# A change to a kernel

A Trainium2 kernel in raw Bass. Each change is traced through the code before it is run; then its result is given, and at the end why.

## The inputs

From the reference program:

~~~python
kernel_name = 'mk_gps_d1_gnn_r8_8e0326'
~~~

The reference program's inputs, by name, type and shape:

~~~text
x: float32 [384, 1024]
src: int32 [6528]
dst: int32 [6528]
edge_type_5: int32 [6528]
L0_gnn_edge_type_weights: float32 [4]
L0_gnn_wq: float32 [1024, 1024]
L0_gnn_bq: float32 [1024]
L0_gnn_wk: float32 [1024, 1024]
L0_gnn_bk: float32 [1024]
L0_gnn_wv: float32 [1024, 1024]
L0_gnn_bv: float32 [1024]
L0_gnn_wiq: float32 [1024, 1024]
L0_gnn_biq: float32 [1024]
L0_gnn_wik: float32 [1024, 1024]
L0_gnn_bik: float32 [1024]
L0_gnn_wiv: float32 [1024, 1024]
L0_gnn_biv: float32 [1024]
L0_gnn_wo: float32 [1024, 1024]
L0_gnn_bo: float32 [1024]
L0_mix_Wqkv: float32 [1024, 3072]
L0_mix_W1: float32 [64, 64]
L0_mix_b1: float32 [64]
L0_mix_W2: float32 [64, 1]
L0_mix_b2: float32 [1]
L0_mix_Wout: float32 [1024, 1024]
L0_mix_bout: float32 [1024]
L0_ffn_q_node_w: float32 [15, 1024]
L0_ffn_q_node_b: float32 [15]
L0_ffn_q_w1: float32 [16, 1024, 64]
L0_ffn_q_b1: float32 [16, 64]
L0_ffn_q_w2: float32 [16, 64, 1024]
L0_ffn_q_b2: float32 [16, 1024]
L0_ffn_k_node_w: float32 [15, 1024]
L0_ffn_k_node_b: float32 [15]
L0_ffn_k_w1: float32 [16, 1024, 64]
L0_ffn_k_b1: float32 [16, 64]
L0_ffn_k_w2: float32 [16, 64, 1024]
L0_ffn_k_b2: float32 [16, 1024]
L0_ffn_v_node_w: float32 [15, 1024]
L0_ffn_v_node_b: float32 [15]
L0_ffn_v_w1: float32 [16, 1024, 64]
L0_ffn_v_b1: float32 [16, 64]
L0_ffn_v_w2: float32 [16, 64, 1024]
L0_ffn_v_b2: float32 [16, 1024]
~~~

## The kernel

This version passes the check below. Parts that the changes do not touch are left out, as marked.

~~~python
from contextlib import ExitStack
import concourse.bass as bass
from concourse import mybir
F32 = mybir.dt.float32
F32R = mybir.dt.float32r
BF16 = mybir.dt.bfloat16
I32 = mybir.dt.int32
ALU = mybir.AluOpType
ACT = mybir.ActivationFunctionType
AX_X = mybir.AxisListType.X
P = 128
N = 384
D = 1024
NT = N // P
KT = D // P
MB = 256
GROUPS = D // MB
DH = 64
# ... lines 19 to 22 left out
EPS = 1e-5
BIG = 1e30
ATT_SCALE = DH ** -0.5
FFN_SCALE = D ** -0.5
# ... lines 27 to 29 left out
U_GNN = 6 * GROUPS
U_OUT = U_GNN + 3 * GROUPS
U_FFN = U_OUT + 2 * GROUPS
UNITS = U_FFN + 6 * GROUPS
U_K0, U_A0, U_Q0 = 0, 1, 2
def mix_v(g):
    return 3 + 6 * g
def chain_unit(u):
    return U_A0 if u == 0 else mix_v((u - 1) // 3) + (1, 2, 4)[(u - 1) % 3] if u < 10 else mix_v(3) + u - 9
# ... lines 39 to 45 stand in the diff
        self.base, self.it, self.step = base, it, step
    def __add__(self, k):
        return Index(self.base + k, self.it, self.step)
    def value(self, times=1, plus=0):
        fixed = self.base * times + plus
        return fixed if self.it is None else self.it * (self.step * times) + fixed
    def slot(self, k):
        assert self.step % k == 0
        return self.base % k
    def turn(self, k):
        assert self.step % k == 0
        return Index(self.base // k, self.it, self.step // k)
class Steps:
    def __init__(self, eng, sem):
        self.eng, self.sem, self.n, self.it, self.per = eng, sem, 0, None, 0
    def begin(self, it, per):
        self.base, self.it, self.per = self.n, it, per
    def end(self, turns):
        assert self.n - self.base == self.per, (self.n - self.base, self.per)
        self.n, self.it = self.base + self.per * turns, None
    def done(self, ins):
        self.n += 1
        ins.then_inc(self.sem, 1)
# ... lines 69 to 75 stand in the diff
T_GNN0 = 14 * GROUPS
def t_gnn(g, h, t):
    return Index(T_GNN0 + 12 * g.base + 3 * h + t, g.it, 12 * g.step)
T_FFN0 = T_GNN0 + 12 * GROUPS
# ... lines 80 to 87 left out
PV_NODE = PV_GNN0 + 4 * GROUPS
# ... lines 89 to 91 left out
S_FFN0 = 24 * GROUPS
# ... lines 93 to 98 left out
def program(nc, x, wstream, ecols, pp_in, table, w1m, w2m, bo, bout, nodes, b2, out):
    with ExitStack() as ctx:
# ... lines 101 to 109 left out
        def sem(name):
            return ctx.enter_context(nc.semaphore(name))
        ident = sb("ident", [P, P], F32)
        pp = sb("pp", [P, PP], F32)
        raw = sb("raw", [P, 2, KT * MB], F32)
        w_hi = [sb(f"w_hi{s}", [P, KT, MB], F32R) for s in range(2)]
        w_lo = [sb(f"w_lo{s}", [P, KT, MB], F32R) for s in range(2)]
        act3 = [P, KT, N]
        T_X, T_Q, T_K, T_V = 0, KT, 2 * KT, 3 * KT
# ... lines 119 to 125 stand in the diff
                [("hi_to_v", [P, T_V * N], F32), ("mask0", [P, NT, N], F32), ("diag", [P, 2, P], F32),
# ... lines 127 to 133 stand in the diff
                 ("b2_raw01", [LEAVES, 2, D], F32)],
                [("x_hi_place2", pad, F32), ("qf_hi", act3, F32R), ("kf_hi", act3, F32R), ("vf_hi", [P, NT, D], F32R),
                 ("x_lo_place2", pad, F32), ("qf_lo", act3, F32R), ("kf_lo", act3, F32R),
                 ("vf_lo", [P, NT, D], F32R)])
# ... lines 138 to 147 left out
        (nat,), (o_acc,), (h_hi,), (out_sb,) = region(
            "region_nat", 12, [("nat", [P, NT, D], F32)], [("o_acc", act3, F32)],
            [("h_hi", act3, F32R)],
            [("out_sb", [P, NT, D], F32)])
        (x_sb,), (p_ring, pT_hi, pT_lo), (x1, b2_raw2) = region(
            "region_x", 18, [("x_sb", [P, NT, D], F32)],
            [("p_ring", [P, PR, N], F32), ("pT_hi", [P, NT, N], F32R), ("pT_lo", [P, NT, N], F32R)],
            [("x1", [P, NT, D], F32), ("b2_raw2", [LEAVES, D], F32)])
        b2_raw = [b2_raw01[:, 0, :], b2_raw01[:, 1, :], b2_raw2]
        (mask8,), (w1_raw, w1_hi, w1_lo, hid, w2bd, row_e), (neg_leaf, nsel, h_tmp, dec, lev1, lev2, lev3, sel) = region(
            "region_mask", 7, [("mask8", [P, NT, N], F32)],
            [("w1_raw", [P, 3 * DH], F32), ("w1_hi", [P, 3 * DH], F32R), ("w1_lo", [P, 3 * DH], F32R), ("hid", [P, 2, N], F32),
             ("w2bd", [P, 2, HG], F32), ("row_e", [HG, N], F32)],
            [("neg_leaf", [P, D], BF16), ("nsel", [P, N], BF16), ("h_tmp", [P, N], F32),
             ("dec", [P, NT, 3, LEAVES], F32), ("lev1", [P, NT * 3, 2], F32), ("lev2", [P, NT * 3, 4], F32),
             ("lev3", [P, NT * 3, 8], F32), ("sel", [P, NT * 3, LEAVES], F32)])
        small = sb("small", [P, 160], F32)
        nbias, esum, rsum = small[:, 0:PR], small[:, PR:2 * PR], small[:, 2 * PR:3 * PR]
        alpha, nalpha = small[:, 18:30], small[:, 30:42]
# ... lines 167 to 173 stand in the diff
        g_bank = [bank(f"g_bank{i}") for i in range(2)]
# ... lines 175 to 181 stand in the diff
        consts_ready = sem("consts_ready")
        w_hi_ready, w_lo_ready, w_lo_pool = sem("w_hi_ready"), sem("w_lo_ready"), sem("w_lo_pool")
        o_half = sem("o_half")
        g_full = sem("g_full")
        g_hi = sem("g_hi")
        g_free = sem("g_free")
        s_full = sem("s_full")
        e_in = sem("e_in")
        e_done = sem("e_done")
        p_ready = sem("p_ready")
        t_full, t_hi = sem("t_full"), sem("t_hi")
        t_free = sem("t_free")
        o_full = sem("o_full")
        o_free = sem("o_free")
# ... lines 196 to 201 stand in the diff
        split_done = sem("split_done")
        node_ready, node_hi_ready, sel_ready = sem("node_ready"), sem("node_hi_ready"), sem("sel_ready")
        sel_taken = sem("sel_taken")
# ... lines 205 to 211 stand in the diff
        def flat(a):
            return a.rearrange("p a b -> p (a b)")
        def next_bias(col, s, it):
            return Index(col + 2, it, 4) if s == 0 else Index(col + 4, it, C_ZERO - (col + 4))
# ... lines 216 to 222 stand in the diff
                if n - 2 in ON_POOL:
                    sp.wait_ge(w_lo_pool, lo_turn(n - 2) + 1)
                else:
                    sp.wait_ge(w_lo_ready, lo_turn(n - 2) + 1)
                sp.dma_start(raw[:, n % 2, :], wstream[n]).then_inc(raw_in[n % 2], 16)
            for t in range(NT):
                sp.wait_ge(out_ready, 2 * (t + 1))
                sp.dma_start(out[t * P:(t + 1) * P, :], out_sb[:, t, :]).then_inc(out_done, 16)
            sp.wait_ge(out_done, 16 * NT)
        @block.gpsimd
        def _(pool):
# ... lines 234 to 279 left out
            def split_lo(n):
                pool.wait_ge(w_hi_ready, n + 1)
                nc.gpsimd.tensor_tensor(flat(w_lo[n % 2][:, :, :]), raw[:, n % 2, :], flat(w_hi[n % 2][:, :, :]),
                                        ALU.subtract).then_inc(w_lo_pool, 1)
# ... lines 284 to 307 left out
            pool.wait_ge(g_full, fill_of(Index(U_GNN + 11)).value())
# ... lines 309 to 312 left out
            pool.wait_ge(g_full, fill_of(Index(U_OUT)).value())
            pool.dma_start(bo_b[:, :], bo.partition_broadcast(P)).then_inc(bias_in, 16)
            pool.dma_start(bout_b[:, :], bout.partition_broadcast(P)).then_inc(bias_in, 16)
            pool.dma_start(node_raw[:, :, :], nodes).then_inc(bias_in, 16)
            pool.dma_start(b2_raw01[:, :, :], b2[:, 0:2, :]).then_inc(x1_in, 16)
            pool.wait_ge(o_free, pv_gnn(Index(GROUPS - 1), HG - 1).value(1, 2))
            for t in range(NT):
# ... lines 320 to 332 stand in the diff
                                             base=0, pattern=[[1, D]], channel_multiplier=-DH))
            nc.gpsimd.affine_select(out=neg_leaf[:, :], in_=neg_leaf[:, :], compare_op=ALU.is_ge, fill=0.0,
                                    base=DH - 1, pattern=[[-1, D]], channel_multiplier=DH).then_inc(leaf_ready, 1)
            nc.gpsimd.memset(nsel[:, :], 0.0).then_inc(leaf_ready, 1)
        @block.scalar
        def _(act):
            own = Steps(act, act_step)
            act.dma_start(pp[:, :], pp_in).then_inc(small_in, 16)
            act.dma_start(ecol_i[:, :, :], ecols).then_inc(small_in, 16)
# ... lines 342 to 348 stand in the diff
                for m in tiles:
                    f = fill_of(n) + m
                    act.wait_ge(g_full, f.value(1, 1))
                    src = g_bank[m][:, 0:N]
                    dst = hi[:, bass.ds(tile.value(1, m), 1), :].rearrange("p a n -> p (a n)")
# ... lines 354 to 357 left out
                    ins.then_inc(g_hi, 1)
            low, high = slice(0, DH), slice(DH, P)
            def take_K(n, m, col):
                act.wait_ge(g_full, (fill_of(n) + m).value(1, 1))
                for a, r in enumerate((low, high)):
                    if col is None:
                        ins = nc.scalar.activation(k_st[r, m, a, :], g_bank[m][r, 0:N], ACT.Copy)
                    else:
                        ins = nc.scalar.activation(k_st[r, m, a, :], g_bank[m][r, 0:N], ACT.Identity,
                                                   bias=pp[r, col + m:col + m + 1])
                ins.then_inc(g_hi, 1)
            def take_Q(n, m, col):
                act.wait_ge(g_full, (fill_of(n) + m).value(1, 1))
                for to_own in (True, False):
                    for a, r in enumerate((low, high)):
# ... lines 373 to 375 left out
                        else:
                            ins = nc.scalar.activation(q_st[to, m, a, :], g_bank[m][r, 0:N], ACT.Identity,
                                                       bias=pp[r, col + m:col + m + 1])
                ins.then_inc(g_hi, 1)
            def take_V(n, half):
                act.wait_ge(g_full, (fill_of(n) + half).value(1, 1))
                t0, nt = (0, 2) if half == 0 else (2, 1)
                nc.scalar.activation(v_hi[:, t0:t0 + nt],
                                     g_bank[half][:, 0:nt * MB].rearrange("p (t h d) -> p t h d", h=HG, d=DH),
                                     ACT.Copy).then_inc(g_hi, 1)
            def take_N(n, half, hi, cols):
                act.wait_ge(g_full, (fill_of(n) + half).value(1, 1))
                t0, nt = (0, 2) if half == 0 else (2, 1)
                nc.scalar.activation(hi[:, t0:t0 + nt, cols],
# ... lines 390 to 401 stand in the diff
                    s = q.slot(PR)
                    act.wait_ge(e_in, q.value(1, 1))
                    tile = p_ring[:, s, :]
                    if kind == "gnn":
                        ins = nc.scalar.activation(tile, tile, ACT.Exp, bias=nbias[:, s:s + 1], scale=-1.0,
                                                   accum_out=esum[:, s:s + 1])
                    else:
                        c = HG * t + h
                        ins = nc.scalar.activation(tile, s_bank[q.slot(3)][:, 0:N], ACT.Exp, bias=nbias[:, s:s + 1],
                                                   scale=alpha[:, c:c + 1], accum_out=esum[:, s:s + 1])
                    ins.then_inc(e_done, 1)
            def take_pT(tile_of, tiles=range(NT)):
                for t in tiles:
                    f = tile_of(t)
                    act.wait_ge(t_full, f.value(1, 1))
                    nc.scalar.activation(pT_hi[:, :, t * P:(t + 1) * P],
                                         t_bank[f.slot(2)][:, 0:N].rearrange("p (m n) -> p m n", n=P),
                                         ACT.Copy).then_inc(t_hi, 1)
            def take_o(g, h, o):
                act.wait_ge(o_full, o.value(1, 1))
                to, far = ((low, high), (high, low))[h % 2]
                nc.scalar.activation(o_acc[to, 2 * g.base + h // 2, :], o_bank[far, 0:N], ACT.Copy).then_inc(o_half, 1)
            zero = Index(0)
            def hidden(g, m):
                act.wait_ge(o_full, pv_hid(g, m).value(1, 1))
                nc.scalar.activation(hid[:, m, :], o_bank[:, 0:N], ACT.Relu,
                                     bias=pp[:, C_MB1:C_MB1 + 1]).then_inc(o_free, 1)
            def tanh_row(g):
                act.wait_ge(t_full, t_mix(g, 0).value(1, 1))
                nc.scalar.activation(row_e[:, :], t_bank[0][0:HG, 0:N], ACT.Tanh, bias=halfb2[0:HG, :],
                                     scale=0.5).then_inc(t_hi, 1)
# ... lines 433 to 436 left out
            def take_alpha(g):
                act.wait_ge(t_full, t_mix(g, 1).value(1, 1))
                nc.scalar.activation(alpha, t_bank[1][:, 0:NT * HG], ACT.Copy).then_inc(t_hi, 1)
# ... lines 440 to 446 stand in the diff
            nc.scalar.activation(w1_hi[:, :], w1_raw[:, :], ACT.Copy).then_inc(w1_ready, 1)
            split_hi(Index(U_A0))
            act.wait_ge(soft_v, 1)
            nc.scalar.activation(wtmp, wtmp, ACT.Exp, scale=-1.0).then_inc(soft_a, 1)
            act.wait_ge(soft_v, 2)
# ... lines 452 to 517 left out
            for gi in range(GROUPS):
# ... lines 519 to 521 left out
                exps("gnn", g, 0)
                split_hi(n + 1)
                take_V(n, 0)
                exps("gnn", g, 1)
# ... lines 526 to 528 left out
                exps("gnn", g, 2)
# ... lines 530 to 532 left out
                exps("gnn", g, 3)
                if more:
                    act.wait_ge(s_full, s_of("gnn", g, 3, 2).value(1, 1))
# ... lines 536 to 540 left out
                if more:
                    take_Q(n + 2, 0, C_BIQ + 2 * (gi + 1))
                take_o(g, 2, pv_gnn(g, 2))
                take_pT(lambda t: t_gnn(g, 3, t))
# ... lines 545 to 559 stand in the diff
            def second_bias(f, n, cols):
                s = n.slot(2)
                nc.scalar.activation(b2_hi[s][:, :], b2_raw[f][:, cols], ACT.Copy).then_inc(b2_hi_ready, 1)
            act.wait_ge(x1_in, 80)
            for f in range(3):
                act.wait_ge(o_full, PV_SEL + f + 1)
                nc.scalar.activation(selT[:, :], o_bank[0:LEAVES, 0:N], ACT.Copy).then_inc(selT_ready, 1)
# ... lines 567 to 576 left out
            for u in range(GROUPS):
                n = Index(UNITS - GROUPS + u)
                cols = slice(u * MB, (u + 1) * MB)
# ... lines 580 to 584 left out
            for t in range(NT):
                q = S_FFN0 + t
                act.wait_ge(e_in, q + 1)
                nc.scalar.activation(pf_ring[:, t, :], s_bank[q % 3][:, 0:N], ACT.Exp, bias=nbias[:, t:t + 1],
                                     scale=FFN_SCALE, accum_out=esum[:, t:t + 1]).then_inc(e_done, 1)
            for t in range(NT):
                act.wait_ge(t_full, T_FFN0 + t + 1)
                nc.scalar.activation(pTf_hi[:, :, t * P:(t + 1) * P],
                                     t_bank[t % 2][:, 0:N].rearrange("p (m n) -> p m n", n=P),
                                     ACT.Copy).then_inc(t_hi, 1)
        @block.vector
        def _(dve):
            own = Steps(dve, dve_step)
            V = nc.vector
            for c, (s, k) in enumerate(((g_free, 2), (e_done, 3), (t_free, 2), (o_free, 1))):
                V.memset(small[:, 153 + c:154 + c], 0.0).then_inc(s, k)
            def split_lo(n):
                s = n.slot(2)
                dve.wait_ge(w_hi_ready, n.value(1, 1))
                V.tensor_tensor(flat(w_lo[s][:, :, :]), raw[:, s, :], flat(w_hi[s][:, :, :]), ALU.subtract) \
                 .then_inc(w_lo_ready, 1)
# ... lines 606 to 612 stand in the diff
                    g_hi_wait(f)
                    src = g_bank[m][:, 0:N]
                    at = bass.ds(tile.value(1, m), 1)
                    h2, l2 = (a[:, at, :].rearrange("p a n -> p (a n)") for a in (hi, lo))
# ... lines 617 to 621 left out
                    ins.then_inc(g_free, 1)
            def take_N(n, half, hi, lo, cols):
                g_hi_wait(fill_of(n) + half)
                t0, nt = (0, 2) if half == 0 else (2, 1)
                V.tensor_tensor(lo[:, t0:t0 + nt, cols], g_bank[half][:, 0:nt * MB].rearrange("p (t m) -> p t m", m=MB),
                                hi[:, t0:t0 + nt, cols], ALU.subtract).then_inc(g_free, 1)
            def take_V(n, half):
                g_hi_wait(fill_of(n) + half)
                t0, nt = (0, 2) if half == 0 else (2, 1)
# ... lines 631 to 633 left out
            def take_K(n, m, col):
# ... lines 635 to 642 left out
                ins.then_inc(g_free, 1)
            def take_Q(n, m, col):
                g_hi_wait(fill_of(n) + m)
                for a, r in enumerate((low, high)):
                    if col is None:
                        ins = V.tensor_tensor(q_lo[r, m, a, :], g_bank[m][r, 0:N], q_st[r, m, a, :], ALU.subtract)
                    else:
                        ins = V.scalar_tensor_tensor(q_lo[r, m, a, :], g_bank[m][r, 0:N], pp[r, col + m:col + m + 1],
                                                     q_st[r, m, a, :], ALU.add, ALU.subtract)
                ins.then_inc(g_free, 1)
            def join(g, h, o):
                dve.wait_ge(o_half, o_turn(o))
# ... lines 655 to 686 stand in the diff
                V.tensor_scalar(ring[:, slot, :], ring[:, slot, :], rsum[:, slot:slot + 1], None, ALU.mult) \
                 .then_inc(p_ready, 1)
            def maxima(kind, g, h, tiles=range(NT)):
                for t in tiles:
# ... lines 691 to 693 left out
                    src = s_bank[q.slot(3)][:, 0:N]
# ... lines 695 to 708 left out
            def take_pT(tile_of, tiles=range(NT)):
                for t in tiles:
                    f = tile_of(t)
                    dve.wait_ge(t_hi, f.value(1, 1))
                    cols = slice(t * P, (t + 1) * P)
# ... lines 714 to 725 left out
            def row_max(g):
                dve.wait_ge(t_hi, t_mix(g, 0).value(1, 1))
                V.reduce_max(rowneg[0:HG, :], row_e[:, :], AX_X).then_inc(t_free, 1)
                dve.wait_ge(t_free, t_mix(g, 0).value(1, 3))
                V.tensor_scalar(rowneg[0:HG, :], rowneg[0:HG, :], -0.5, None, ALU.mult).then_inc(row_v, 1)
# ... lines 731 to 735 left out
            def take_alpha(g):
                dve.wait_ge(t_hi, t_mix(g, 1).value(1, 1))
                V.tensor_scalar(nalpha, t_bank[1][:, 0:NT * HG], -1.0, None, ALU.mult).then_inc(t_free, 1)
                dve.wait_ge(t_free, t_mix(g, 1).value(1, 3))
            def take_chain(u, m):
                take_T(Index(chain_unit(u)), act_hi, act_lo, Index(T_Q + 2 * u), Index(C_BQKV + 2 * u), tiles=(m,))
            def keep_N(n, half):
                cols = slice((n.base - U_OUT) * MB, (n.base - U_OUT + 1) * MB)
                dve.wait_ge(g_full, (fill_of(n) + half).value(1, 1))
# ... lines 745 to 754 stand in the diff
            own.done(V.tensor_copy(flat(ecol[:, :, :]), flat(ecol_i[:, :, :])))
            V.scalar_tensor_tensor(ekey[:, :], ecol[:, 0, :], float(N), ecol[:, 1, :], ALU.mult, ALU.add) \
             .then_inc(key_ready, 1)
            dve.wait_ge(consts_ready, 3)
# ... lines 759 to 762 left out
            V.tensor_scalar(wtmp, wtmp, 1.0, None, ALU.add).then_inc(soft_v, 1)
# ... lines 764 to 767 left out
            V.tensor_scalar(w8, wtmp2, 1.0 / ATT_SCALE, None, ALU.mult).then_inc(soft_v, 1)
            dve.wait_ge(w1_ready, 1)
            V.tensor_tensor(w1_lo[:, :], w1_raw[:, :], w1_hi[:, :], ALU.subtract).then_inc(w1_ready, 1)
# ... lines 771 to 845 left out
            for gi in range(GROUPS):
# ... lines 847 to 881 left out
                take_pT(lambda t: t_gnn(g, 3, t))
                if more:
                    take_Q(n + 2, 1, C_BIQ + 2 * (gi + 1))
# ... lines 885 to 921 stand in the diff
                last = V.tensor_tensor(dd[:, t, :], o_bank[:, t * 48:(t + 1) * 48], pp[:, C_NB:C_NB + 48], ALU.add)
            last.then_inc(o_free, 1)
            dve.wait_ge(o_free, 1 + PV_NODE + 2)
# ... lines 925 to 937 left out
            def first_linear(f, n, tile):
                split_lo(n + 1)
                for m in range(2):
# ... lines 941 to 945 left out
                    at = bass.ds(tile.value(1, m), 1)
# ... lines 947 to 971 left out
            for u in range(GROUPS):
                n = Index(UNITS - GROUPS + u)
                cols = slice(u * MB, (u + 1) * MB)
# ... lines 975 to 985 left out
            for t in range(NT):
                dve.wait_ge(t_hi, T_FFN0 + t + 1)
                cols = slice(t * P, (t + 1) * P)
                V.tensor_tensor(pTf_lo[:, :, cols], t_bank[t % 2][:, 0:N].rearrange("p (m n) -> p m n", n=P),
                                pTf_hi[:, :, cols], ALU.subtract).then_inc(t_free, 1)
            for t in range(NT):
                for half in range(2):
                    cols = slice(half * 512, (half + 1) * 512)
# ... lines 994 to 997 left out
        def _(pe):
            mm = nc.tensor.matmul
# ... lines 1000 to 1004 left out
            def unit_ready(n):
                if n.it is None and n.base in ON_POOL:
                    pe.wait_ge(w_lo_pool, lo_turn(n.base) + 1)
                else:
                    pe.wait_ge(w_lo_ready, n.value(1, lo_turn(n.base) + 1 - n.base))
            def taken(f):
                pe.wait_ge(g_free, f.value(1, 2))
            def gemm_T(n, src_hi, src_lo, k0=0, tiles=(0, 1), after=None, halfway=None, at_start=None,
                       at_end=None, between=None):
                s = n.slot(2)
                for m in tiles:
# ... lines 1016 to 1020 left out
                    for k in range(KT):
                        w2 = (w_hi[s][:, k, c], w_lo[s][:, k, c])
                        at = k0 + k if isinstance(k0, int) else bass.ds(k0.value(1, k), 1)
                        x2 = [a[:, at, :] if isinstance(k0, int) else a[:, at, :].rearrange("p a n -> p (a n)")
# ... lines 1025 to 1039 left out
            def gemm_N(n, src_hi, src_lo, k0, half, after=None, halfway=None, at_end=None, between=None):
                s = n.slot(2)
                if half == 0:
                    unit_ready(n)
                pe.wait_ge(g_free, (fill_of(n) + half).value(1, 1))
                for t in ((0, 1), (2,))[half]:
                    out = g_bank[half][:, (t % 2) * MB:(t % 2) * MB + MB]
                    c = slice(t * P, (t + 1) * P)
                    for k in range(KT):
                        x2 = (src_hi[:, k0 + k, c], src_lo[:, k0 + k, c])
                        w2 = (w_hi[s][:, k, :], w_lo[s][:, k, :])
                        for a, b in ((0, 0), (0, 1), (1, 0)):
                            last = mm(out, x2[a], w2[b], start=k == 0 and a + b == 0,
                                      stop=not after and k == KT - 1 and a == 1)
                        if at_end and (k, t) == (KT - 2, 0):
                            at_end()
                        if halfway and (k, t) == ((KT - 1, 0), (KT // 2 - 1, 2))[half]:
                            halfway()
                        if between:
                            between(t, k)
# ... lines 1060 to 1079 stand in the diff
                    q = s_of(kind, g, h, t)
                    pe.wait_ge(e_done, q.value(1, 1))
                    c = slice(t * P, (t + 1) * P)
                    out = s_bank[q.slot(3)][:, 0:N]
                    mm(out, q_st[:, m, a, c], k_st[:, m, a, :], start=True, stop=False)
                    mm(out, q_lo[:, m, a, c], k_st[:, m, a, :], start=False, stop=True).then_inc(s_full, 1)
            def head_T(kind, g, h, tile_of, tiles):
                for t in tiles:
                    q, f = s_of(kind, g, h, t), tile_of(t)
                    pe.wait_ge(p_ready, q.value(1, 1))
                    pe.wait_ge(t_free, f.value(1, 1))
# ... lines 1091 to 1094 left out
            def head_out(h, last_tile, o):
                pe.wait_ge(t_free, last_tile.value(1, 3))
# ... lines 1097 to 1125 left out
            def hidden_layer(g, m):
                pe.wait_ge(o_free, pv_hid(g, m).value(1, 1))
# ... lines 1128 to 1131 left out
                last.then_inc(o_full, 1)
            def score_row(g):
                pe.wait_ge(o_free, pv_hid(g, 1).value(1, 2))
                pe.wait_ge(t_free, t_mix(g, 0).value(1, 1))
# ... lines 1136 to 1138 left out
            def weights_T(g):
                pe.wait_ge(row_v, g.value(2, 2))
                pe.wait_ge(t_free, t_mix(g, 1).value(1, 1))
                for t in range(NT):
                    last = mm(t_bank[1][:, t * HG:(t + 1) * HG], row_e[:, t * P:(t + 1) * P], ident[0:HG, 0:HG],
# ... lines 1144 to 1151 stand in the diff
                    key_tiles(((0, 6), (1, 2), (1, 6)).index((m, k)))
            def in_A(m, k):
                if (m, k) in ((0, 2), (0, 7), (1, 4)):
                    key_tiles(3 + ((0, 2), (0, 7), (1, 4)).index((m, k)))
# ... lines 1156 to 1222 left out
            for gi in range(GROUPS):
# ... lines 1224 to 1237 left out
                if gi == GROUPS - 1:
                    pe.wait_ge(split_done, GROUPS)
                rest_of_group("gnn", g, n, lambda h, t: t_gnn(g, h, t), lambda h: pv_gnn(g, h), next_tile)
            for u in (2, 3):
# ... lines 1242 to 1260 stand in the diff
                    for t in range(NT):
                        last = nc.tensor.transpose(o_bank[:, t * 48:(t + 1) * 48], h_tmp[0:48, t * P:(t + 1) * P],
                                                   ident[0:48, 0:48])
                    last.then_inc(o_full, 1)
                def leaf_tiles():
                    pe.wait_ge(sel_ready, 1)
                    pe.wait_ge(o_free, PV_SEL + f + 1)
# ... lines 1268 to 1270 left out
                    last.then_inc(o_full, 1)
                for u in range(GROUPS):
                    n = Index(U_FFN + 8 * f + u)
                    def leaf_mask(m, out):
                        if u == 0 and m == 0:
                            pe.wait_ge(o_free, PV_SEL + f + 2)
                        cols = slice(u * MB + m * P, u * MB + (m + 1) * P)
# ... lines 1278 to 1307 left out
            end = fill_of(Index(UNITS))
# ... lines 1309 to 1322 left out
            for t in range(NT):
                c = slice(t * P, (t + 1) * P)
                pe.wait_ge(t_free, T_FFN0 + t + 3)
                for half in range(2):
                    if t:
                        pe.wait_ge(out_ready, 2 * (t - 1) + half + 1)
                    cols = slice(half * 512, (half + 1) * 512)
                    product(g_bank[half][:, :], [((pTf_hi[:, m, c], pTf_lo[:, m, c]),
                                                  (vf_hi[:, m, cols], vf_lo[:, m, cols]))
                                                 for m in range(NT)]).then_inc(g_full, 1)
def kernel(**inputs):
    import numpy as np
    import concourse.bacc as bacc
    from concourse.bass_utils import run_bass_kernel_spmd
    def arr(name):
# ... lines 1338 to 1343 stand in the diff
        return [m[g] for g in range(GROUPS) for m in (k, q, v)]
    gnn = {k: arr("L0_gnn_" + k) for k in ("wq", "wk", "wv", "wiq", "wik", "wiv", "wo")}
    t = {k: units(w.T) for k, w in gnn.items()}
    wqkv = arr("L0_mix_Wqkv")
# ... lines 1348 to 1353 left out
        if g < GROUPS - 1:
            mix[mix_v(g) + 3], mix[mix_v(g) + 5] = mk[g + 1], mq[g + 1]
    for u, w in enumerate(list(t["wq"]) + list(t["wk"]) + list(t["wv"])):
# ... lines 1357 to 1363 stand in the diff
    assert wstream.shape == (UNITS, P, KT * MB)
    def wide(v):
        return np.broadcast_to(v.reshape(1, -1), (P, v.size))
    node_b = np.zeros((3, LEAVES), np.float32)
# ... lines 1368 to 1401 left out
~~~

## The check

Each version is built for the chip and then run in the instruction-level simulator with its race detector on. The run must end, and the outputs must be finite and agree with the reference within bounds. A version can fail by a data race, a semaphore race, a deadlock, NaN or inf, wrong values, a read of memory that it has not written, or a refusal by the build. The simulator fills memory that was never written with NaN and refuses most reads of bytes that still belong to an earlier tile.

## Change 1, to the kernel above

~~~diff
--- before.py
+++ after.py
@@ -39,7 +39,8 @@
 ON_POOL = (U_GNN + 4, U_GNN + 5, U_GNN + 7, U_GNN + 8, U_GNN + 10, U_GNN + 11, U_OUT + 1)
 def lo_turn(n):
     return sum((u in ON_POOL) == (n in ON_POOL) for u in range(n))
-LN_FILLS = KT
+LN_FILLS = 2 * NT
+WO_END = (1, 4, 5, 8)
 PRE = LN_FILLS
 class Index:
     def __init__(self, base, it=None, step=0):
@@ -69,7 +70,7 @@
         self.eng.wait_ge(self.sem, self.n if self.it is None else self.it * self.per + self.n)
 def fill_of(n):
     late = n.base >= U_FFN
-    return Index(2 * n.base + PRE + (LN_FILLS if late else 0), n.it, 2 * n.step)
+    return Index(2 * n.base + PRE + (LN_FILLS - 2 * GROUPS if late else 0), n.it, 2 * n.step)
 T_MIX0 = 0
 def t_mix(g, k):
     return Index(T_MIX0 + 14 * g.base + k, g.it, 14 * g.step)
@@ -119,7 +120,7 @@
         pad = [P, KT * N]
         edge_pad = [P, 28 * N + 32 * N - (24 * N + NT * N + 2 * P)]
         (act_hi, act_lo), (_, mask0, diag, _, ecol_i, ecol, ekey, edup, etmp, eidx, ew, tri, junk), \
-            (oTm_hi, oTg_hi, y_acc, node_raw, node_hi, node_lo, _, oTm_lo, oTg_lo, bo_b, bout_b, b2_raw01), \
+            (oTm_hi, oTg_hi, y_acc, _, node_raw, node_hi, node_lo, _, oTm_lo, oTg_lo, bo_b, bout_b, b2_raw01), \
             (_, qf_hi, kf_hi, vf_hi, _, qf_lo, kf_lo, vf_lo) = region(
                 "region_act", 96,
                 [("act_hi", [P, 4 * KT, N], F32R), ("act_lo", [P, 4 * KT, N], F32R)],
@@ -127,7 +128,7 @@
                  ("to_lo_end", edge_pad, F32), ("ecol_i", [P, 3, ET], I32), ("ecol", [P, 3, ET], F32),
                  ("ekey", [P, ET], F32), ("edup", [P, ET], F32), ("etmp", [P, ET], F32), ("eidx", [P, ET], I32),
                  ("ew", [P, ET], F32), ("tri", [P, P], F32), ("junk", [P, 4, P], BF16)],
-                [("oTm_hi", act3, F32R), ("oTg_hi", act3, F32R), ("y_acc", [P, NT, D], F32),
+                [("oTm_hi", act3, F32R), ("oTg_hi", act3, F32R), ("y_acc", [P, NT, 512], F32), ("rest_of_k_hi", [P, NT * 512], F32),
                  ("node_raw", [P, KT, 48], F32), ("node_hi", [P, KT, 48], F32R), ("node_lo", [P, KT, 48], F32R),
                  ("rest_of_v_hi", [P, KT * (N - 3 * 48)], F32),
                  ("oTm_lo", act3, F32R), ("oTg_lo", act3, F32R), ("bo_b", [P, D], F32), ("bout_b", [P, D], F32),
@@ -167,7 +168,7 @@
         rowneg, rowsum, rowinv, halfb2 = (small[:, c:c + 1] for c in range(42, 46))
         w8, wtmp, wtmp2 = small[:, 48:52], small[:, 52:56], small[:, 56:60]
         mv = small[:, 60:66].rearrange("p (t c) -> p t c", c=2)
-        ve, rec, rstd, ntmp = (small[:, 66 + 3 * i:69 + 3 * i] for i in range(4))
+        ve, nmr, rstd, ntmp = (small[:, 66 + 3 * i:69 + 3 * i] for i in range(4))
         stats = small[:, 80:152].rearrange("p (t c) -> p t c", t=NT)
         def bank(name):
             return ctx.enter_context(nc.psum_tensor(name, [P, 512], F32))
@@ -175,7 +176,8 @@
         s_bank = [bank(f"s_bank{i}") for i in range(3)]
         t_bank = [bank(f"t_bank{i}") for i in range(2)]
         o_bank = bank("o_bank")
-        x_in, small_in = sem("x_in"), sem("small_in")
+        wo_bank = [s_bank, [t_bank[0], t_bank[1], o_bank]]
+        x_in, small_in = [sem(f"x_in{t}") for t in range(NT)], sem("small_in")
         w1_in, x1_in, bias_in = sem("w1_in"), sem("x1_in"), sem("bias_in")
         table_set, table_in, edge_out = sem("table_set"), sem("table_in"), sem("edge_out")
         raw_in = [sem("raw_in0"), sem("raw_in1")]
@@ -196,6 +198,7 @@
         key_ready, key_full, key_free = sem("key_ready"), sem("key_full"), sem("key_free")
         soft_a, soft_v = sem("soft_a"), sem("soft_v")
         ln_v, ln_a = sem("ln_v"), sem("ln_a")
+        wo_full, ln_root = sem("wo_full"), sem("ln_root")
         half_ready = sem("half_ready")
         row_v, row_a_sem = sem("row_v"), sem("row_a_sem")
         w1_ready = sem("w1_ready")
@@ -205,7 +208,6 @@
         leaf_ready = sem("leaf_ready")
         selT_ready = sem("selT_ready")
         b2_hi_ready, b2_ready = sem("b2_hi_ready"), sem("b2_ready")
-        x1_ready = sem("x1_ready")
         out_ready, out_done = sem("out_ready"), sem("out_done")
         dve_step, act_step, pool_step = sem("dve_step"), sem("act_step"), sem("pool_step")
         block = ctx.enter_context(nc.Block())
@@ -216,7 +218,7 @@
         @block.sync
         def _(sp):
             for t in range(NT):
-                sp.dma_start(x_sb[:, t, :], x[t * P:(t + 1) * P, :]).then_inc(x_in, 16)
+                sp.dma_start(x_sb[:, t, :], x[t * P:(t + 1) * P, :]).then_inc(x_in[t], 16)
             for s in range(2):
                 sp.dma_start(raw[:, s, :], wstream[s]).then_inc(raw_in[s], 16)
             for n in range(2, UNITS):
@@ -320,13 +322,6 @@
                 pool.dma_start(x1[:, t, :], x[t * P:(t + 1) * P, :]).then_inc(x1_in, 16)
             pool.dma_start(b2_raw2[:, :], b2[:, 2, :]).then_inc(x1_in, 16)
             split_gnn(3)
-            pool.wait_ge(bias_in, 48)
-            own.done(nc.gpsimd.tensor_tensor(bo_b[:, :], bo_b[:, :], bout_b[:, :], ALU.add))
-            pool.wait_ge(x1_in, 80)
-            own.done(nc.gpsimd.tensor_tensor(x1[:, :, :], x1[:, :, :], bo_b[:, None, :].to_broadcast([P, NT, D]),
-                                             ALU.add))
-            pool.wait_ge(g_free, fill_of(Index(U_OUT + GROUPS)).value(1, 2))
-            nc.gpsimd.tensor_tensor(x1[:, :, :], x1[:, :, :], y_acc[:, :, :], ALU.add).then_inc(x1_ready, 1)
             pool.wait_ge(e_done, 3 + S_FFN0)
             own.done(nc.gpsimd.memset(neg_leaf[:, :], -BIG))
             own.done(nc.gpsimd.affine_select(out=neg_leaf[:, :], in_=neg_leaf[:, :], compare_op=ALU.is_ge, fill=0.0,
@@ -342,7 +337,9 @@
             def split_hi(n):
                 s = n.slot(2)
                 act.wait_ge(raw_in[s], n.turn(2).value(16, 16))
-                if not (n.it is None and n.base < 2):
+                if n.it is None and U_OUT + 6 <= n.base <= U_FFN:
+                    act.wait_ge(wo_full, WO_END[n.base - U_OUT - 6])
+                elif not (n.it is None and n.base < 2):
                     act.wait_ge(g_full, fill_of(n + -1).value())
                 nc.scalar.activation(flat(w_hi[s][:, :, :]), raw[:, s, :], ACT.Copy).then_inc(w_hi_ready, 1)
             def take_T(n, hi, tile, bias, func=ACT.Identity, tiles=(0, 1)):
@@ -390,12 +387,19 @@
                                      g_bank[half][:, 0:nt * MB].rearrange("p (t m) -> p t m", m=MB),
                                      ACT.Copy).then_inc(g_hi, 1)
             def take_norm(fill0):
-                for k in range(KT):
-                    act.wait_ge(g_full, fill0 + k + 1)
-                    nc.scalar.activation(act_hi[:, k, :], g_bank[k % 2][:, 0:N], ACT.Copy).then_inc(g_hi, 1)
-            def root(n):
-                act.wait_ge(ln_v, 2 * n + 1)
-                nc.scalar.activation(rstd, rec, ACT.Sqrt).then_inc(ln_a, 1)
+                for t in range(NT):
+                    for j in range(2):
+                        act.wait_ge(g_full, fill0 + 2 * t + j + 1)
+                        nc.scalar.activation(act_hi[:, 4 * j:4 * j + 4, t * P:(t + 1) * P],
+                                             g_bank[j][:, :].rearrange("p (k n) -> p k n", n=P),
+                                             ACT.Copy).then_inc(g_hi, 1)
+            def norm(src, n):
+                for t in range(NT):
+                    act.wait_ge(ln_v, 2 * (NT * n + t) + 1)
+                    nc.scalar.activation(rstd[:, t:t + 1], nmr[:, t:t + 1], ACT.Sqrt).then_inc(ln_root, 1)
+                    act.wait_ge(ln_v, 2 * (NT * n + t) + 2)
+                    nc.scalar.activation(nat[:, t, :], src[:, t, :], ACT.Identity, bias=nmr[:, t:t + 1],
+                                         scale=rstd[:, t:t + 1]).then_inc(ln_a, 1)
             def exps(kind, g, h, tiles=range(NT)):
                 for t in tiles:
                     q = s_of(kind, g, h, t)
@@ -440,7 +444,7 @@
                 act.wait_ge(t_hi, t_mix(g, 1).value(1, 1))
             def take_chain(u, m):
                 take_T(Index(chain_unit(u)), act_hi, Index(T_Q + 2 * u), Index(C_BQKV + 2 * u), tiles=(m,))
-            root(0)
+            norm(x_sb, 0)
             split_hi(Index(U_K0))
             take_norm(0)
             act.wait_ge(w1_in, 96)
@@ -545,15 +549,17 @@
                 if more:
                     take_Q(n + 2, 1, C_BIQ + 2 * (gi + 1))
                 take_o(g, 3, pv_gnn(g, 3))
+            split_hi(Index(U_OUT + 3))
+            split_hi(Index(U_OUT + 4))
             act.wait_ge(bias_in, 48)
             nc.scalar.activation(flat(node_hi[:, :, :]), flat(node_raw[:, :, :]), ACT.Copy).then_inc(node_hi_ready, 1)
-            with act.Fori(0, 3) as it:
-                for s in range(2):
-                    split_hi(Index(U_OUT + s + 3, it, 2))
-            root(1)
+            split_hi(Index(U_OUT + 5))
+            for n in range(U_OUT + 6, U_FFN + 1):
+                split_hi(Index(n))
+            norm(x1, 1)
             take_norm(fill_of(Index(U_FFN)).value() - LN_FILLS)
             act.wait_ge(o_full, PV_NODE + 1)
-            nc.scalar.activation(h_tmp[0:48, :], o_bank[0:48, 0:N], ACT.Copy).then_inc(o_free, 1)
+            nc.scalar.activation(h_tmp[0:48, :], s_bank[0][0:48, 0:N], ACT.Copy).then_inc(o_free, 1)
             def first_linear(f, n, tile):
                 split_hi(n + 1)
                 take_T(n, h_hi, tile, tile + (C_B1 + KT * f), func=ACT.Relu)
@@ -606,7 +612,7 @@
             low, high = slice(0, DH), slice(DH, P)
             def g_hi_wait(f):
                 late = f.base >= fill_of(Index(U_OUT)).value()
-                dve.wait_ge(g_hi, (f + (-4 * GROUPS if late else 0)).value(1, 1))
+                dve.wait_ge(g_hi, (f + (-2 * GROUPS if late else 0)).value(1, 1))
             def take_T(n, hi, lo, tile, bias, tiles=(0, 1)):
                 for m in tiles:
                     f = fill_of(n) + m
@@ -655,32 +661,26 @@
                 r = (low, high)[h % 2]
                 k = 2 * g.base + h // 2
                 V.tensor_tensor(o_acc[r, k, :], o_bank[r, 0:N], o_acc[r, k, :], ALU.add).then_inc(o_free, 1)
-            def norm(src, n):
-                chunks = 2 if n == 0 else GROUPS
-                if n == 0:
-                    for t in range(NT):
-                        for c in range(2):
-                            last = V.bn_stats(stats[:, t, 6 * c:6 * c + 6], src[:, t, c * 512:(c + 1) * 512])
-                    own.done(last)
-                for t in range(NT):
-                    last = V.bn_aggr(mv[:, t, :], stats[:, t, 0:6 * chunks])
+            def norm(src, n, t, chunks):
+                for c in chunks:
+                    last = V.bn_stats(stats[:, t, 6 * c:6 * c + 6], src[:, t, c * 512:(c + 1) * 512])
                 own.done(last)
-                own.done(V.tensor_scalar(ve, mv[:, :, 1], EPS, None, ALU.add))
-                V.reciprocal(rec, ve).then_inc(ln_v, 1)
-                dve.wait_ge(ln_a, n + 1)
-                own.done(V.tensor_tensor(ntmp, rstd, rstd, ALU.mult))
-                own.done(V.tensor_tensor(ntmp, ntmp, ve, ALU.mult))
-                own.done(V.tensor_scalar(ntmp, ntmp, -0.5, 1.5, ALU.mult, ALU.add))
-                own.done(V.tensor_tensor(rstd, rstd, ntmp, ALU.mult))
-                for t in range(NT):
-                    last = V.tensor_scalar(nat[:, t, :], src[:, t, :], mv[:, t, 0:1], rstd[:, t:t + 1],
-                                           ALU.subtract, ALU.mult)
-                last.then_inc(ln_v, 1)
-            def take_norm(fill0):
-                for k in range(KT):
-                    g_hi_wait(Index(fill0 + k))
-                    V.tensor_tensor(act_lo[:, k, :], g_bank[k % 2][:, 0:N], act_hi[:, k, :], ALU.subtract) \
-                     .then_inc(g_free, 1)
+                own.done(V.bn_aggr(mv[:, t, :], stats[:, t, 0:12]))
+                col = slice(t, t + 1)
+                own.done(V.tensor_scalar(ve[:, col], mv[:, t, 1:2], EPS, None, ALU.add))
+                V.reciprocal(nmr[:, col], ve[:, col]).then_inc(ln_v, 1)
+                dve.wait_ge(ln_root, NT * n + t + 1)
+                own.done(V.scalar_tensor_tensor(ntmp[:, col], rstd[:, col], ve[:, col], rstd[:, col], ALU.mult, ALU.mult))
+                own.done(V.tensor_scalar(ntmp[:, col], ntmp[:, col], -0.5, 1.5, ALU.mult, ALU.add))
+                own.done(V.tensor_tensor(rstd[:, col], rstd[:, col], ntmp[:, col], ALU.mult))
+                V.scalar_tensor_tensor(nmr[:, col], mv[:, t, 0:1], -1.0, rstd[:, col], ALU.mult, ALU.mult) \
+                 .then_inc(ln_v, 1)
+            def take_norm(fill0, t):
+                for j in range(2):
+                    g_hi_wait(Index(fill0 + 2 * t + j))
+                    at = act_lo[:, 4 * j:4 * j + 4, t * P:(t + 1) * P]
+                    V.tensor_tensor(at, g_bank[j][:, :].rearrange("p (k n) -> p k n", n=P),
+                                    act_hi[:, 4 * j:4 * j + 4, t * P:(t + 1) * P], ALU.subtract).then_inc(g_free, 1)
             def normalise(ring, q, slot):
                 dve.wait_ge(e_done, q.value(1, 4))
                 own.done(V.reciprocal(rsum[:, slot:slot + 1], esum[:, slot:slot + 1]))
@@ -745,10 +745,12 @@
                 t0, nt = (0, 2) if half == 0 else (2, 1)
                 V.tensor_copy(y_acc[:, t0:t0 + nt, cols],
                               g_bank[half][:, 0:nt * MB].rearrange("p (t m) -> p t m", m=MB)).then_inc(g_free, 1)
-            dve.wait_ge(x_in, 16 * NT)
-            norm(x_sb, 0)
+            for t in range(NT):
+                dve.wait_ge(x_in[t], 16)
+                norm(x_sb, 0, t, (0, 1))
+            for t in range(NT):
+                take_norm(0, t)
             split_lo(Index(U_K0))
-            take_norm(0)
             dve.wait_ge(small_in, 32)
             V.tensor_scalar(halfb2[0:HG, :], pp[0:HG, C_MB2:C_MB2 + 1], 0.5, None, ALU.mult).then_inc(half_ready, 1)
             V.scalar_tensor_tensor(wtmp, etw, -1.0, etw, ALU.mult, ALU.max).then_inc(soft_v, 1)
@@ -885,37 +887,46 @@
                 else:
                     keep_N(n + 2, 1)
             join(Index(GROUPS - 1), HG - 1, pv_gnn(Index(GROUPS - 1), HG - 1))
-            for u in range(2, GROUPS):
-                split_lo(Index(U_OUT + u + 1))
+            def add_N(n, u):
                 for half in range(2):
-                    keep_N(Index(U_OUT + u), half)
-            split_lo(Index(U_OUT + GROUPS + 1))
+                    dve.wait_ge(g_full, (fill_of(n) + half).value(1, 1))
+                    t0, nt = (0, 2) if half == 0 else (2, 1)
+                    at = x1[:, t0:t0 + nt, u * MB:(u + 1) * MB]
+                    V.tensor_tensor(at, at, g_bank[half][:, 0:nt * MB].rearrange("p (t m) -> p t m", m=MB),
+                                    ALU.add).then_inc(g_free, 1)
+                dve.wait_ge(g_free, (fill_of(n) + 1).value(1, 3))
+            def add_wo(c, t):
+                dve.wait_ge(wo_full, 2 + 4 * c + t)
+                at = x1[:, t, c * 512:(c + 1) * 512]
+                own.done(V.tensor_tensor(at, at, wo_bank[c][t][:, :], ALU.add))
+            def add_bias(row):
+                own.done(V.tensor_tensor(x1[:, :, :], x1[:, :, :], row[:, None, :].to_broadcast([P, NT, D]), ALU.add))
+            split_lo(Index(U_OUT + 3))
+            dve.wait_ge(bias_in, 48)
+            dve.wait_ge(x1_in, 80)
+            add_bias(bo_b)
+            add_N(Index(U_OUT + 2), 2)
+            split_lo(Index(U_OUT + 4))
+            add_bias(bout_b)
+            split_lo(Index(U_OUT + 5))
+            add_N(Index(U_OUT + 3), 3)
+            own.done(V.tensor_tensor(x1[:, :, 0:512], x1[:, :, 0:512], y_acc[:, :, :], ALU.add))
             dve.wait_ge(node_hi_ready, 1)
             V.tensor_tensor(flat(node_lo[:, :, :]), flat(node_raw[:, :, :]), flat(node_hi[:, :, :]), ALU.subtract) \
              .then_inc(node_ready, 1)
-            dve.wait_ge(x1_ready, 1)
-            def add_N(n, u, cols):
-                for half in range(2):
-                    dve.wait_ge(g_full, (fill_of(n) + half).value(1, 1))
-                    t0, nt = (0, 2) if half == 0 else (2, 1)
-                    V.tensor_tensor(x1[:, t0:t0 + nt, cols], x1[:, t0:t0 + nt, cols],
-                                    g_bank[half][:, 0:nt * MB].rearrange("p (t m) -> p t m", m=MB),
-                                    ALU.add).then_inc(g_free, 1)
-                    dve.wait_ge(g_free, (fill_of(n) + half).value(1, 3))
-                    if u == GROUPS - 1 and half == 0:
-                        dve.wait_ge(ln_v, 2)
-                    for t in range(t0, t0 + nt):
-                        last = V.bn_stats(stats[:, t, 6 * u:6 * u + 6], x1[:, t, cols])
-                return last
-            for u in range(GROUPS):
-                n = Index(U_OUT + GROUPS + u)
-                cols = slice(u * MB, (u + 1) * MB)
-                if u:
-                    split_lo(n + 1)
-                last = add_N(n, u, cols)
-            own.done(last)
-            norm(x1, 1)
-            take_norm(fill_of(Index(U_FFN)).value() - LN_FILLS)
+            split_lo(Index(U_OUT + 6))
+            for t in range(NT):
+                add_wo(0, t)
+                V.bn_stats(stats[:, t, 0:6], x1[:, t, 0:512])
+            split_lo(Index(U_OUT + 7))
+            split_lo(Index(U_FFN))
+            for t in range(NT):
+                if t == 2:
+                    take_norm(fill_of(Index(U_FFN)).value() - LN_FILLS, 0)
+                add_wo(1, t)
+                norm(x1, 1, t, (1,))
+            for t in (1, 2):
+                take_norm(fill_of(Index(U_FFN)).value() - LN_FILLS, t)
             dve.wait_ge(o_full, PV_NODE + 2)
             dd = dec[:, :, :, :].rearrange("p t f c -> p t (f c)")
             for t in range(NT):
@@ -1060,20 +1071,14 @@
                     if after:
                         last = after(t, out)
                 last.then_inc(g_full, 1)
-            def norm_T(n, fill0, each=None):
-                pe.wait_ge(ln_v, 2 * n + 2)
-                for k in range(KT):
-                    pe.wait_ge(g_free, fill0 + k + 1)
-                    for t in range(NT):
-                        last = nc.tensor.transpose(g_bank[k % 2][:, t * P:(t + 1) * P], nat[:, t, k * P:(k + 1) * P],
+            def norm_T(n, fill0, t):
+                pe.wait_ge(ln_a, NT * n + t + 1)
+                for j in range(2):
+                    pe.wait_ge(g_free, fill0 + 2 * t + j + 1)
+                    for k in range(4 * j, 4 * j + 4):
+                        last = nc.tensor.transpose(g_bank[j][:, k % 4 * P:(k % 4 + 1) * P], nat[:, t, k * P:(k + 1) * P],
                                                    ident[:, :])
                     last.then_inc(g_full, 1)
-                    if each and k >= 2:
-                        each(k - 2)
-                if each:
-                    for k in (KT - 2, KT - 1):
-                        pe.wait_ge(g_free, fill0 + k + 3)
-                        each(k)
             def head_scores(kind, g, h):
                 m, a = h // 2, h % 2
                 for t in range(NT):
@@ -1144,8 +1149,9 @@
                               start=True, stop=True)
                 last.then_inc(t_full, 1)
             pe.wait_ge(consts_ready, 1)
-            norm_T(0, 0)
-            taken(fill_of(Index(0)))
+            for t in range(NT):
+                norm_T(0, 0, t)
+            taken(fill_of(Index(U_K0)) + -1)
             first = Index(0)
             def in_K(m, k):
                 if (m, k) in ((0, 6), (1, 2), (1, 6)):
@@ -1242,19 +1248,44 @@
                 for half in range(2):
                     gemm_N(Index(U_OUT + u), oTm_hi, oTm_lo, 0, half)
             pe.wait_ge(split_done, 2 * GROUPS)
-            with pe.Fori(0, 2) as it:
-                for s in range(2):
-                    for half in range(2):
-                        gemm_N(Index(U_OUT + GROUPS + s, it, 2), oTg_hi, oTg_lo, 0, half)
+            pe.wait_ge(e_done, 3 + S_FFN0)
+            ln_fill = fill_of(Index(U_FFN)).value() - LN_FILLS
+            def node_scores(c, end):
+                for k in range(KT):
+                    for a, b in ((node_hi, act_hi), (node_hi, act_lo), (node_lo, act_hi)):
+                        last = mm(s_bank[0][0:48, c], a[:, k, :], b[:, k, c], start=k == 0 and b is act_hi and a is node_hi,
+                                  stop=k == KT - 1 and a is node_lo)
+                if end:
+                    last.then_inc(o_full, 1)
+            for u in range(GROUPS):
+                n = Index(U_OUT + GROUPS + u)
+                c, kh = u // 2, u % 2
+                s = n.slot(2)
+                if u == 2:
+                    pe.wait_ge(t_free, T_FFN0 + 2)
+                    pe.wait_ge(o_free, PV_NODE + 1)
+                unit_ready(n)
+                hi, lo = (w[s][:, :, :].rearrange("p a b -> p (a b)").rearrange("p (k m) -> p k m", m=512)
+                          for w in (w_hi, w_lo))
+                for t in range(NT):
+                    ct = slice(t * P, (t + 1) * P)
+                    for k in range(4):
+                        x2 = (oTg_hi[:, 4 * kh + k, ct], oTg_lo[:, 4 * kh + k, ct])
+                        w2 = (hi[:, k, :], lo[:, k, :])
+                        for a, b in ((0, 0), (0, 1), (1, 0)):
+                            last = mm(wo_bank[c][t][:, :], x2[a], w2[b], start=kh + k + a + b == 0,
+                                      stop=kh == 1 and k == 3 and a == 1)
+                        if (u, t, k) == (3, 2, 1):
+                            norm_T(1, ln_fill, 0)
+                    if kh or t == NT - 1:
+                        last.then_inc(wo_full, 1)
+            norm_T(1, ln_fill, 1)
             pe.wait_ge(node_ready, 1)
-            pe.wait_ge(o_free, PV_NODE + 1)
-            def node_scores(k):
-                for a, b in ((node_hi, act_hi), (node_hi, act_lo), (node_lo, act_hi)):
-                    last = mm(o_bank[0:48, 0:N], a[:, k, :], b[:, k, :], start=k == 0 and b is act_hi and a is node_hi,
-                              stop=k == KT - 1 and a is node_lo)
-                if k == KT - 1:
-                    last.then_inc(o_full, 1)
-            norm_T(1, fill_of(Index(U_FFN)).value() - LN_FILLS, node_scores)
+            pe.wait_ge(g_free, ln_fill + 4 + 2)
+            node_scores(slice(0, 2 * P), False)
+            norm_T(1, ln_fill, 2)
+            pe.wait_ge(g_free, ln_fill + 6 + 2)
+            node_scores(slice(2 * P, N), True)
             for f in range(3):
                 def node_tiles():
                     pe.wait_ge(o_free, PV_NODE + 2)
@@ -1338,6 +1369,8 @@
         return np.asarray(inputs[name])
     def units(w):
         return np.ascontiguousarray(w.reshape(KT, P, GROUPS, MB).transpose(2, 1, 0, 3)).reshape(GROUPS, P, KT * MB)
+    def halves(w):
+        return np.ascontiguousarray(w.reshape(2, KT // 2, P, 2, 512).transpose(3, 0, 2, 1, 4)).reshape(4, P, KT * MB)
     def rows(w):
         return np.ascontiguousarray(w.reshape(-1, P).T)
     def grouped(k, q, v):
@@ -1357,7 +1390,7 @@
         mix[chain_unit(u)] = w
     stream = [mix[n] for n in range(U_GNN)]
     stream += grouped(t["wik"], t["wiq"], t["wiv"])
-    stream += list(units(arr("L0_mix_Wout"))) + list(t["wo"])
+    stream += list(units(arr("L0_mix_Wout"))) + list(halves(gnn["wo"].T))
     for f in "qkv":
         stream += list(first[f]) + list(second[f])
     wstream = np.stack(stream)
~~~

### Trace

1. The diff in order.
- `LN_FILLS` goes 8 to 6, and `WO_END` is new.
- `fill_of` now subtracts 2*GROUPS when late.
- `y_acc` shrinks to 512 columns, with filler `rest_of_k_hi` behind it. `rec` becomes `nmr`.
- `wo_bank` aliases s_bank, t_bank and o_bank. `x_in` becomes three semaphores; `wo_full` and `ln_root` are new, `x1_ready` goes.
- Pool loses the bias and x1 sums.
- ACT: `split_hi` waits on `wo_full` for some units; `take_norm` and `norm` go per row tile t; the tail is reordered; h_tmp reads `s_bank[0]`.
- DVE: `g_hi_wait` offset is -8; `norm` and `take_norm` go per t; `split_lo(U_K0)` moves behind them; `add_N` is rewritten, and `add_wo` and `add_bias` come in.
- PE: `norm_T` per t, `taken(... + -1)`, Wo units into six banks, node scores in `s_bank[0]`.
- Host: `halves` for wo.

2. Fill numbers. GROUPS=4, so U_GNN=24, U_OUT=36, U_FFN=44. `fill_of(0)`=6, `fill_of(36)`=78, unit 39 ends with fill 85. `fill_of(44)` = 88+6+6-8 = 92, so the second norm has fills 86..91. Units 40..43 make no g_bank fill. The numbering has no gap, and fill 86 is even, so bank 0 as before.

3. g_hi. Fills 0..77 each get one g_hi increment: 78. Fills 78..85 are taken by `keep_N` and `add_N`, with none. For fill 86 the wait is 86-8+1 = 79, the first increment of the second ACT `take_norm`. The offset is right.

4. First norm. Does it run? DVE t=0 increments ln_v to 1; ACT waits `2*0+1`, makes rstd, and ln_root becomes 1; DVE waits 1, refines, and ln_v becomes 2; ACT writes nat and ln_a becomes 1. At t=1 the values are 3, 2, 4, 2; at t=2 they are 5, 3, 6, 3. All three DVE norms come before any DVE `take_norm`, and all three ACT norms before ACT's `take_norm`. This phase advances. PE's `norm_T(0,0,t)` waits ln_a t+1, and g_free at most 6, which DVE's takes supply.

5. `taken(fill_of(Index(U_K0)) + -1)` waits g_free >= 7. Starting from 2, that means fills 0..4 are taken, while fill 5 (k 4..7, columns 256..383) may still be open. Could the K product read act_lo too early? `unit_ready` waits w_lo_ready >= 1, and the first increment is `split_lo(Index(U_K0))`, now after all of `take_norm` on the strictly FIFO vector queue. The call inside gemm_T is in left-out lines, so this is not fully visible; the printed move of split_lo fits it.

6. Wo counters. PE increments `wo_full` once at u=0 (t=2), three times at u=1, once at u=2, three at u=3: totals 1, 4, 5, 8, equal to `WO_END`. `split_hi(42)` waits 1, unit 40 finished; 43 waits 4; 44 waits 5. `add_wo(c,t)` waits 2+4c+t: 2,3,4 and 6,7,8, each being the end of that bank's accumulation. These agree.

7. Banks. `wo_bank[0]` is s_bank, and PE waits `e_done` 3+S_FFN0 before writing. `wo_bank[1]` holds t_bank and o_bank, guarded by `t_free` T_FFN0+2 and `o_free` PV_NODE+1 at u=2. One output is 512 fp32 columns, exactly a 2 KiB bank. Node scores enter `s_bank[0]` after `g_free` ln_fill+6, reached only after DVE's `add_wo(0,0)`. No overlap is seen.

8. Second norm on PE. At (u,t,k)=(3,2,1) it calls `norm_T(1, ln_fill, 0)`, waiting ln_a >= 4. By then `wo_full` is 7, because the t=0 and t=1 products are complete. DVE's `add_wo(1,0)` needs 6, then `norm(x1, 1, 0, (1,))` brings ln_v to 7 and 8 (6 from the first norm), and ACT gives ln_a 4. PE makes fills 86 and 87 with g_free >= 87, 88, met after fills 84 and 85 are added. PE then finishes t=2, and wo_full is 8.

9. Second norm, DVE against ACT. DVE's loop: t=0 add and norm; t=1 `add_wo(1,1)` waits 7, norm, ln_v 9 and 10. At t=2 comes first `if t == 2: take_norm(fill_of(Index(U_FFN)).value() - LN_FILLS, 0)`, and only then `add_wo(1, 2)` and `norm(x1, 1, 2, (1,))`. Who supplies g_hi 79 for that take?

10. ACT's printed sequence is `norm(x1, 1)` and then `take_norm(...)`. ACT's `norm` loops over all of `range(NT)` with no take inside. At t=2 it waits `ln_v` >= 2*(3+2)+1 = 11. ln_v 11 is the reciprocal in DVE's `norm(x1, 1, 2, ...)`, behind DVE's wait for g_hi 79. g_hi 79 comes from ACT's `take_norm`, behind the ln_v 11 wait. ACT waits for DVE and DVE for ACT, on any timing.

11. Could another increment break the cycle? ln_v is incremented only in DVE's `norm`, six times in the first pass and four before the block, giving 10. g_hi stands at 78 by step 3, from ACT only. Neither queue can skip a wait. PE meanwhile runs `norm_T(1, ln_fill, 1)` after ln_a 5, stops for g_free 89, and cannot help.

12. Remaining places. x1 is loaded by DMA and DVE waits `x1_in` 80 and `bias_in` 48 before its first sum. `y_acc` holds columns 0..511 for units 36 and 37, and columns 512 on are added directly by `add_N` with u=2, 3. The filler keeps node_raw's offset. `bn_aggr` reads 12 statistics, with 0:6 from the first half and 6:12 from the second. ACT's nat write over o_acc follows wo_full, itself after split_done 8. Nothing fails earlier here.

13. Weighing. The circular wait of steps 9 to 11 is certain and reached on every schedule. The visibility gap of step 5 is at most a possibility and has a likely guard. The forecast is a hang in the second layer norm: DVE at g_hi 79, ACT at ln_v 11.

Verdict before the run: it deadlocks (chance of passing: 3 in 100).

### Result

The version deadlocked.

~~~text
DeadlockException: Deadlock detected!
simulate(): machine quiescent with 42 timeline(s) still parked — deadlock:
  core 0 I-1425: parked on SemWait { wait: SyncWait { sync_type: semaphore, id: 134, ant_name: Some("ln_v"), wait_mode: sem_ge_imm, wait_value: Some(11), wait_reg: None }, receive_overhead_ns: 8 }
  core 0 I-148: parked on SemWait { wait: SyncWait { sync_type: semaphore, id: 114, ant_name: Some("w_lo_ready"), wait_mode: sem_ge_imm, wait_value: Some(39), wait_reg: None }, receive_overhead_ns: 0 }
  core 0 I-3451: parked on SemWait { wait: SyncWait { sync_type: semaphore, id: 118, ant_name: Some("g_hi"), wait_mode: sem_ge_imm, wait_value: Some(79), wait_reg: None }, receive_overhead_ns: 7 }
[cut]
~~~

## Trying a fix

Steps 9 to 11 found it. I-3451 is the vector wait for g_hi 79, I-1425 the scalar wait for ln_v 11. The repair must let ACT take tile 0 before its norm of tile 2, matching the early take on DVE, so that its early place stays.

~~~diff
--- before.py
+++ after.py
@@ -387,6 +387,6 @@
                                      g_bank[half][:, 0:nt * MB].rearrange("p (t m) -> p t m", m=MB),
                                      ACT.Copy).then_inc(g_hi, 1)
-            def take_norm(fill0):
-                for t in range(NT):
+            def take_norm(fill0, tiles=range(NT)):
+                for t in tiles:
                     for j in range(2):
                         act.wait_ge(g_full, fill0 + 2 * t + j + 1)
@@ -394,6 +394,6 @@
                                              g_bank[j][:, :].rearrange("p (k n) -> p k n", n=P),
                                              ACT.Copy).then_inc(g_hi, 1)
-            def norm(src, n):
-                for t in range(NT):
+            def norm(src, n, tiles=range(NT)):
+                for t in tiles:
                     act.wait_ge(ln_v, 2 * (NT * n + t) + 1)
                     nc.scalar.activation(rstd[:, t:t + 1], nmr[:, t:t + 1], ACT.Sqrt).then_inc(ln_root, 1)
@@ -557,6 +557,9 @@
             for n in range(U_OUT + 6, U_FFN + 1):
                 split_hi(Index(n))
-            norm(x1, 1)
-            take_norm(fill_of(Index(U_FFN)).value() - LN_FILLS)
+            ln_fill = fill_of(Index(U_FFN)).value() - LN_FILLS
+            norm(x1, 1, (0, 1))
+            take_norm(ln_fill, (0,))
+            norm(x1, 1, (2,))
+            take_norm(ln_fill, (1, 2))
             act.wait_ge(o_full, PV_NODE + 1)
             nc.scalar.activation(h_tmp[0:48, :], s_bank[0][0:48, 0:N], ACT.Copy).then_inc(o_free, 1)
~~~

ACT now needs only g_full 87 and 88 after tile 1. PE fills these banks after ln_a 4, so g_hi reaches 79 and 80, DVE goes on to the reciprocal, and ln_v reaches 11. All increments keep their number and order. The early write to act_hi covers bytes of oTm_hi, last used in units 36 to 39. The remaining risk is a race in the shared banks or left-out lines that the hang hid. Chance of passing: 83 in 100.

The patched version passed the check.

The pass confirms that the cycle is gone and that no later fault hid behind it in the simulator; the patched version was not run on a chip. The patch cures the fault: ACT takes tile 0 between its norms of tiles 1 and 2, the order that DVE already had. It adds no wait and gives up nothing of the change. The try's sentence that all increments keep their order holds for each semaphore alone: across semaphores, the patch moves ACT's `g_hi` 79 and 80 ahead of its `ln_root` 6 and `ln_a` 6. That units 36 and 37 also read `oTm_hi` rests on left-out lines.

## Why change 1 failed

The deciding rule is that of in-order queues: where each of two engines has the other's next increment behind its own wait, neither can advance. It comes from the code and from the Trainium skill's PSUM page, which calls the ScalarE and VectorE queues strict FIFO. Before the change, DVE finished its whole `norm(x1, 1)` before its first take of that norm's fills, so ACT's `root(1)` did not depend on any of those takes. A chip would hang as well (not run).

The trace in hindsight. The forecast before the first run was right, and steps 9 to 11 decided it. The recounts agree: fills 86 to 91, `wo_full` totals 1, 4, 5 and 8, and PE held at `g_free` 89 with 88 reached. Step 5 rested on left-out lines for where `unit_ready` is called, and said so; the patched version ran to its end with the same lines and showed no race there. The failing run did get as far as the second norm, which bears out step 4's finding that the first one advances. Step 12's reading of the data placement was not tested past the hang by the failing run; the pass of the patched version agrees with it.

To carry over. When a whole-tensor stage is split into per-tile turns on several engines, write each engine's order of turns side by side and follow the waits between them. A turn moved earlier on one engine must not wait for an increment that the feeding engine makes only after a wait for one of the first engine's later turns; here DVE's take of tile 0 did, through ACT's norm of tile 2.
